# A change to a kernel

A Trainium2 kernel in raw Bass. Each change is traced through the code before it is run; then its result is given, and at the end why.

## The inputs

From the reference program:

~~~python
kernel_name = 'mk_flamingo_gated_d4_seqx_r4_b9c0dd'
~~~

The reference program's inputs, by name, type and shape:

~~~text
x: float32 [4, 1024, 256]
ctx_768: float32 [4, 77, 192]
mask_BxS2_bk0: bool [4, 77]
g_xattn: float32 [4]
g_ffn: float32 [4]
L0_xattn_ln_x_g: float32 [192]
L0_xattn_ln_x_b: float32 [192]
L0_xattn_ln_l_g: float32 [256]
L0_xattn_ln_l_b: float32 [256]
L0_xattn_qn_g: float32 [64]
L0_xattn_kn_g: float32 [64]
L0_xattn_Wq: float32 [256, 256]
L0_xattn_Wkv: float32 [512, 192]
L0_xattn_Wlkv: float32 [512, 256]
L0_xattn_Wo: float32 [256, 256]
L0_xattn_bo: float32 [256]
L0_ffn_router_w: float32 [256, 8]
L0_ffn_router_b: float32 [8]
L0_ffn_expert_w: float32 [8, 256, 256]
L0_ffn_expert_b: float32 [8, 256]
L1_xattn_Wq: float32 [256, 256]
L1_xattn_bq: float32 [256]
L1_xattn_Wk: float32 [192, 256]
L1_xattn_bk: float32 [256]
L1_xattn_Wv: float32 [192, 256]
L1_xattn_bv: float32 [256]
L1_xattn_Wo: float32 [256, 256]
L1_xattn_bo: float32 [256]
L1_ffn_gate_w: float32 [256, 8]
L1_ffn_w1: float32 [8, 256, 128]
L1_ffn_w2: float32 [8, 128, 256]
L1_ffn_w3: float32 [8, 256, 128]
L2_xattn_Wq: float32 [256, 1024]
L2_xattn_Wkv: float32 [192, 2048]
L2_xattn_Wproj: float32 [1024, 256]
L2_xattn_bproj: float32 [256]
L2_ffn_kernel: float32 [256, 256]
L2_ffn_bias: float32 [256]
L2_ffn_a: float32 [256, 16]
L2_ffn_b: float32 [16, 256]
L3_xattn_Wq: float32 [256, 256]
L3_xattn_bq: float32 [256]
L3_xattn_Wk: float32 [192, 256]
L3_xattn_bk: float32 [256]
L3_xattn_Wv: float32 [192, 256]
L3_xattn_bv: float32 [256]
L3_xattn_W1: float32 [256, 512]
L3_xattn_b1: float32 [512]
L3_xattn_W2: float32 [512, 256]
L3_xattn_b2: float32 [256]
L3_ffn_router_w: float32 [8, 256]
L3_ffn_w1: float32 [8, 256, 1024]
L3_ffn_b1: float32 [8, 1024]
L3_ffn_w2: float32 [8, 1024, 256]
L3_ffn_b2: float32 [8, 256]
~~~

## The kernel

This version passes the check below. Parts that the changes do not touch are left out, as marked.

~~~python
from contextlib import ExitStack, contextmanager
import concourse.bass as bass
from concourse import mybir
F32 = mybir.dt.float32
BF16 = mybir.dt.bfloat16
U8 = mybir.dt.uint8
U32 = mybir.dt.uint32
ALU = mybir.AluOpType
ACT = mybir.ActivationFunctionType
AX = mybir.AxisListType
P = 128
B, S, D = 4, 1024, 256
T = S // P
DK = D // P
BLK = 512
NB = S // BLK
TB = BLK // P
M = 77
# ... lines 19 to 21 left out
H0, DH0 = 4, 64
H1, DH1 = 16, 16
H2, DH2 = 16, 64
G = DK
HG = H1 // G
# ... lines 27 to 44 left out
def flamingo_kernel(nc, a, out, upto=8):
    ctx = ExitStack()
    with ctx:
        named = []
        def sb(name, shape, dt=F32, stack=ctx):
            named.append(name)
            name = name if stack is ctx else f"{name}_{len(named)}"
            return stack.enter_context(nc.sbuf_tensor(name, shape, dt))
# ... lines 53 to 55 left out
        def bank(i, n=512):
            return psum[:, 512 * i:512 * i + n]
# ... lines 58 to 64 left out
        def stage(name, count):
# ... lines 66 to 70 left out
                def _(sp):
                    sp.sem_clear(range(old[0].num, old[-1].num + 1))
# ... lines 73 to 76 left out
        ident = sb("ident", [P, P])
# ... lines 78 to 82 left out
        tg = sb("tg", [P, 8])
        neg_half = sb("neg_half", [P, 16])
        rank = sb("rank", [P, T, E])
# ... lines 86 to 92 stand in the diff
        prob = sb("prob", [P, B * T])
        taken = sb("taken", [P, E])
        x = sb("x", [P, T, D])
        xn = sb("xn", [P, T, D])
        xT = sb("xT", [P, DK, S])
# ... lines 98 to 107 left out
        w0_o = wsb("w0_o", [P, DK, D])
# ... lines 109 to 118 left out
        w2_q = wsb("w2_q", [P, DK, H2 * DH2])
        w2_kv = wsb("w2_kv", [P, 2, 2 * H2 * DH2])
        w2_o = wsb("w2_o", [P, H2 * DH2 // P, D])
# ... lines 122 to 138 left out
        def loaded(eng, group):
            eng.wait_ge(*loads[group])
# ... lines 141 to 145 left out
        with stage("prepare", 9) as (block, (zeroed, selected, tanhed, maxed, absmax, scaled,
# ... lines 147 to 179 left out
            def _(pool):
# ... lines 181 to 198 left out
                def choose(ap, op, value, base, pattern, mult):
                    pool.affine_select(out=ap, in_=ap, compare_op=op, fill=value, base=base, pattern=pattern,
                                       channel_multiplier=mult).then_inc(selected, 1)
                choose(ident[:, :], ALU.not_equal, 1.0, 0, [[-1, P]], 1)
                choose(upper[:, :], ALU.is_ge, 0.0, 0, [[1, P]], -1)
                choose(head_of_feature[:, :], ALU.is_ge, 0.0, 0, [[-DH1, HG]], 1)
# ... lines 205 to 211 stand in the diff
                pool.wait_ge(maxed, 1)
                pool.partition_all_reduce(kscale[:, 1:2], kscale[:, 0:1], P,
                                          bass.bass_isa.ReduceOp.max).then_inc(absmax, 1)
            @block.scalar
            def _(act):
                loaded(act, "cols")
                act.activation(tg[:, :], cols[:, COLS["gates"]:COLS["gates"] + 8], ACT.Tanh).then_inc(tanhed, 1)
            @block.vector
            def _(dve):
                dve.memset(zeros[:, :, :], 0.0).then_inc(cleared, 1)
# ... lines 222 to 244 left out
        def tiles_of(c):
            return range(c * TB, (c + 1) * TB)
        def tok(t):
            return slice(t * P, (t + 1) * P)
        def blk(c):
            return slice(c * BLK, (c + 1) * BLK)
# ... lines 251 to 285 left out
                def _(pe):
                    for c in range(NB):
                        for t in tiles_of(c):
                            pe.wait_ge(normed, T * (rounds - 1) + t + 1)
                            for k in range(DK):
                                pe.transpose(bank(DK * c + k)[:, tok(t % TB)], xn[:, t, tok(k)],
                                             ident[:, :]).then_inc(turned, 1)
# ... lines 293 to 302 left out
        def project_stage(name, o_tok, w, group, chunks, gate, c0=0, count=T):
            with stage(name, 4) as (block, (turned, evac, summed, updated)), ExitStack() as tmp:
                oT = sb("oT", [P, 2, chunks, P], stack=tmp)
# ... lines 306 to 327 left out
                def _(act):
                    for t in range(count):
                        act.wait_ge(turned, chunks * (t + 1))
                        if t >= 2:
                            act.wait_ge(summed, t - 1)
                        for i in range(per):
                            n = min(4, chunks - 4 * i)
                            act.activation(oT[:, t % 2, 4 * i:4 * i + n, :],
                                           bank(per * (t % 2) + i, n * P).rearrange("p (k q) -> p k q", q=P),
                                           ACT.Copy).then_inc(evac, 1)
                @block.vector
                def _(dve):
                    for t in range(count):
# ... lines 341 to 346 stand in the diff
                c_tok = sb("c_tok", [M, C], stack=tmp)
                c_nrm = sb("c_nrm", [M, C], stack=tmp)
# ... lines 349 to 384 left out
                def _(pool):
                    pool.wait_ge(stated, 2)
                    pool.tensor_scalar(rs[:, 0:1], mv[:, 1:2], EPS, None, ALU.add).then_inc(added, 1)
                    pool.wait_ge(added, 1)
                    pool.tensor_tensor(rs[:, 1:2], rs[:, 0:1], neg_half[0:M, 0:1], ALU.pow).then_inc(powed, 1)
                @block.tensor
                def _(pe):
                    pe.wait_ge(cs, 16)
                    pe.transpose(bank(0, M), c_tok[:, 0:P], ident[0:M, 0:M])
                    pe.transpose(bank(1, M)[0:C1, :], c_tok[:, P:C], ident[0:M, 0:M]).then_inc(turned, 1)
                    pe.wait_ge(normed, 1)
                    pe.transpose(bank(2, M), c_nrm[:, 0:P], ident[0:M, 0:M])
                    pe.transpose(bank(3, M)[0:C1, :], c_nrm[:, P:C], ident[0:M, 0:M]).then_inc(turned, 1)
                @block.scalar
                def _(act):
                    act.wait_ge(turned, 1)
                    act.activation(ctxT[:, 0, :], bank(0, M), ACT.Copy).then_inc(evac, 1)
                    act.activation(ctxT[0:C1, 1, :], bank(1, M)[0:C1, :], ACT.Copy).then_inc(evac, 1)
                    act.wait_ge(turned, 2)
                    act.activation(cnT[:, 0, :], bank(2, M), ACT.Identity, bias=col("ln_x_b", 0),
                                   scale=col("ln_x_g", 0)).then_inc(evac, 1)
                    act.activation(cnT[0:C1, 1, :], bank(3, M)[0:C1, :], ACT.Identity,
                                   bias=col("ln_x_b", 1)[0:C1, :], scale=col("ln_x_g", 1)[0:C1, :]).then_inc(evac, 1)
        NK0 = T + 1
        KEYS0 = S + M
        def key_rows(j):
            return P if j < T else M
# ... lines 412 to 422 stand in the diff
                @block.tensor
                def _(pe):
                    loaded(pe, "w0")
                    def turn_tile(j):
# ... lines 427 to 434 left out
                        mm.then_inc(turned, 1)
# ... lines 436 to 464 left out
                def _(act):
                    def evacuate(j):
# ... lines 467 to 469 left out
                        if j < T:
                            act.activation(qT[:, :, tok(j)], both[:, 0:DK, :], ACT.Identity,
                                           scale=col("qn_g"), bias=0.0)
                        for i in range(2):
                            r = slice(DH0 * i, DH0 * (i + 1))
                            op = act.activation(kT[r, i::2, j * P:j * P + n], both[r, DK:2 * DK, :], ACT.Identity,
                                                scale=col("kn_g")[r, :], bias=0.0)
                        op.then_inc(evac, 1)
                    for j in range(NK0):
                        n = key_rows(j)
                        lo = 0 if j < T else D
                        act.wait_ge(qk_done, j + 1)
                        if j >= 2:
# ... lines 483 to 490 stand in the diff
                    evacuate(NK0 - 2)
                    evacuate(NK0 - 1)
                @block.vector
                def _(dve):
                    def scale_tile(j):
# ... lines 496 to 498 left out
                        if j >= 2:
                            dve.wait_ge(turned, j - 1)
                        dve.tensor_tensor(qk[0:n, j % 2, h * DH0:].rearrange("p (h d) -> p h d", d=DH0),
                                          qk_bank(j)[0:n, h * DH0:].rearrange("p (h d) -> p h d", d=DH0),
                                          ri[0:n, j, h:].unsqueeze(2).to_broadcast([n, 2 * H0 - h, DH0]),
                                          ALU.mult).then_inc(normed, 1)
                    def bf_tile(j):
                        n = key_rows(j)
                        dve.wait_ge(evac, j + 1)
                        if j < T:
                            dve.tensor_copy(qTb[:, :, tok(j)], qT[:, :, tok(j)])
# ... lines 510 to 516 stand in the diff
                        dve.wait_ge(squared, j + 1)
                        dve.tensor_reduce(ss[0:n, j, h:], sq[0:n, j % 2, h * DH0:].rearrange("p (h d) -> p h d", d=DH0),
                                          AX.X, ALU.add).then_inc(summed, 1)
# ... lines 520 to 527 left out
                def _(pool):
                    for i in range(2):
                        pool.memset(kT[DH0 * (1 - i):DH0 * (2 - i), i::2, :], 0.0).then_inc(cleared, 1)
                    pool.wait_ge(cleared, 2)
                    for j in range(NK0):
                        n = key_rows(j)
                        h = 0 if j < T else H0
                        pool.wait_ge(summed, j + 1)
                        pool.tensor_scalar(fl[0:n, j, h:], ss[0:n, j, h:], 1.0 / DH0, 1e-16, ALU.mult,
                                           ALU.max).then_inc(floored, 1)
# ... lines 538 to 551 stand in the diff
                    return divmod(u, NB)
                def ring(u, j):
                    return bank(3 + (u * R + j + 1) % 3)
                @block.tensor
                def _(pe):
                    def score_max(u, q):
# ... lines 558 to 560 left out
                        if u * TB + q:
                            pe.wait_ge(maxed, u * TB + q)
# ... lines 563 to 578 left out
                    def turn_max(u):
                        pe.wait_ge(maxed, TB * (u + 1))
                        bank_free(u, -1)
                        for q in range(TB):
                            mm = pe.transpose(ring(u, -1)[0:1, tok(q)], mx[:, u % 2, q:q + 1], ident[:, :])
                        mm.then_inc(turned, 1)
                    def scores(u, j):
                        h, c = unit(u)
                        w = key_rows(j)
                        if j == 0:
                            pe.wait_ge(shifted, u + 1)
# ... lines 590 to 592 left out
                        pe.matmul(ring(u, j)[0:w, :], ones_bf[0:1, 0:w], shift[:, u % 2, :],
                                  start=False, stop=True).then_inc(sdone, 1)
                    def values(u, j):
                        h = unit(u)[0]
                        n = u * NK0 + j
                        w = key_rows(j)
# ... lines 599 to 609 stand in the diff
                    for n in range(UNITS * NK0 + 2):
                        u, j = divmod(n, NK0)
                        if u < UNITS:
                            scores(u, j)
# ... lines 614 to 620 left out
                def _(act):
                    for n in range(UNITS * NK0):
                        u, j = divmod(n, NK0)
                        w = key_rows(j)
# ... lines 625 to 631 stand in the diff
                def _(dve):
                    def find_shift(u):
                        for q in range(TB):
                            dve.wait_ge(scored, u * TB + q + 1)
                            dve.tensor_reduce(mx[:, u % 2, q:q + 1], psum[:, 0:KEYS0], AX.X,
                                              ALU.max).then_inc(maxed, 1)
                        dve.wait_ge(turned, u + 1)
                        dve.tensor_scalar(shift[:, u % 2, :], ring(u, -1)[0:1, :], -1.0, None,
                                          ALU.mult).then_inc(shifted, 1)
# ... lines 641 to 651 stand in the diff
                        if u + 1 < UNITS:
                            find_shift(u + 1)
                        outputs(u)
# ... lines 655 to 672 left out
        def moe0_stage():
            with stage("moe0", 10) as (block, (logged, centred, exped, step, weighted, turned, wt_ready,
# ... lines 675 to 722 left out
                def _(dve):
                    chain = chained(dve, step)
                    total, inverse, best, order, gate = (s1[:, i, :] for i in range(5))
# ... lines 726 to 847 left out
                    def update(t):
                        dve.wait_ge(down, PAIRS * (t + 1))
                        dve.scalar_tensor_tensor(out=x[:, t, :], in0=bank(5 + t % 2, D), scalar=tg[:, 5:6],
                                                 in1=x[:, t, :], op0=ALU.mult, op1=ALU.add).then_inc(updated, 1)
# ... lines 852 to 894 left out
                def _(act):
                    for i in range(G * NB):
                        g, c = divmod(i, NB)
                        act.wait_ge(q_done, i + 1)
                        act.activation(qT[:, g, blk(c)], bank(i % 2), ACT.Identity,
                                       bias=col(bq, g)).then_inc(q_evac, 1)
# ... lines 901 to 922 left out
                def _(pool):
                    for g in range(G):
                        pool.tensor_copy(vbig[:, :, g, DH1::DH1 + 1], head_of_row[:, :, :])
                    for i in range(G * NB):
                        g, c = divmod(i, NB)
                        pool.wait_ge(q_evac, i + 1)
                        pool.tensor_copy(qTb[:, g, blk(c)], qT[:, g, blk(c)])
        def small_shift_stage(name, qTb, kbdb, shift, clip):
            with stage(name, 5) as (block, (scored, maxed, capped, turned, shifted)), ExitStack() as tmp:
                mx = sb("mx", [P, T, H1], stack=tmp)
# ... lines 933 to 966 left out
                def _(act):
                    for c in range(NB):
                        act.wait_ge(turned, c + 1)
                        act.activation(shift[:, blk(c)], bank(6 + c)[0:H1, :], ACT.Copy,
                                       scale=-1.0).then_inc(shifted, 1)
# ... lines 972 to 974 left out
                pt = sb("pt", [P, NPT, BLK], stack=tmp)
                rc = sb("rc", [P, 2, TB, HG], stack=tmp)
# ... lines 977 to 1036 left out
        def clipped_attend_stage(name, qT, kbd, vbig, shift, o_tok):
            with stage(name, 7) as (block, (sdone, clipped, shifted, edone, pv, recd, ok)), ExitStack() as tmp:
                NPT = 4
                sc = sb("sc", [P, NPT, BLK], stack=tmp)
                pt = sb("pt", [P, NPT, BLK], stack=tmp)
                rc = sb("rc", [P, 2, TB, HG], stack=tmp)
# ... lines 1043 to 1049 left out
                def _(pe):
                    def scores(n):
# ... lines 1052 to 1059 left out
                    def values(n):
# ... lines 1061 to 1066 left out
                        for q in range(TB):
                            mm = pe.matmul(bank(4 + 2 * (u % 2) + q // 2)[:, VW * (q % 2):VW * (q % 2 + 1)],
                                           pt[0:w, n % NPT, tok(q)], vbig[0:w, ch, g, :],
                                           start=(ch == 0 and q % 2 == 0), stop=(ch == len(CH) - 1),
                                           skip_group_check=True)
# ... lines 1072 to 1078 left out
                def _(act):
                    for n in range(NB * N):
# ... lines 1081 to 1085 left out
                        act.activation(pt[0:w, n % NPT, :], sc[0:w, n % NPT, :], ACT.Exp,
                                       scale=float(DH1) ** -0.5).then_inc(edone, 1)
                @block.vector
                def _(dve):
# ... lines 1090 to 1104 left out
                    def subtract(n):
                        w = CH[where(n)[2]][1]
                        dve.wait_ge(clipped, n + 1)
                        dve.tensor_tensor(sc[0:w, n % NPT, :], sc[0:w, n % NPT, :], bank(2 + n % 2)[0:w, :],
                                          ALU.add).then_inc(shifted, 1)
                    for n in range(total):
                        w = CH[where(n)[2]][1]
                        dve.wait_ge(sdone, n + 1)
                        if n >= NPT:
                            dve.wait_ge(edone, n - NPT + 1)
# ... lines 1115 to 1118 left out
                        if n >= len(CH) + 3 and (n - 3) % len(CH) == 0:
                            normalise((n - 3) // len(CH) - 1)
                    subtract(total - 1)
# ... lines 1122 to 1128 stand in the diff
                    for j in range(KC2):
                        for kc, r in enumerate((P, C1)):
                            mm = pe.matmul(bank(j // 4)[:, (j % 4) * M:(j % 4 + 1) * M], w2_kv[0:r, kc, tok(j)],
                                           ctxT[0:r, kc, :], start=(kc == 0), stop=(kc == 1))
                    mm.then_inc(k_done, 1)
                    for i in range(2):
                        for kc, r in enumerate((P, C1)):
                            mm = pe.matmul(bank(2 + i)[0:M, :], ctxT[0:r, kc, :],
                                           w2_kv[0:r, kc, H2 * DH2 + 512 * i:H2 * DH2 + 512 * (i + 1)],
                                           start=(kc == 0), stop=(kc == 1))
                        mm.then_inc(v_done, 1)
                @block.scalar
# ... lines 1141 to 1251 stand in the diff
                @block.tensor
                def _(pe):
                    loaded(pe, "lora")
# ... lines 1255 to 1259 left out
                    for t in range(T):
                        if t >= 4:
                            pe.wait_ge(updated, t - 3)
# ... lines 1263 to 1268 left out
                def _(act):
                    for c in range(NB):
                        act.wait_ge(a_done, c + 1)
                        act.activation(lowT[:, c, :], bank(c)[0:16, :], ACT.Copy).then_inc(a_evac, 1)
                @block.vector
                def _(dve):
                    for t in range(T):
                        dve.wait_ge(summed, t + 1)
                        dve.scalar_tensor_tensor(out=x[:, t, :], in0=bank(2 + t % 4, D), scalar=tg[:, 6:7],
                                                 in1=x[:, t, :], op0=ALU.mult, op1=ALU.add).then_inc(updated, 1)
        def mlp3_stage(o_tok):
            with stage("mlp3", 6) as (block, (turned, evac, h_done, h_evac, summed, updated)), ExitStack() as tmp:
                oT = sb("oT", [P, DK, S], stack=tmp)
# ... lines 1282 to 1324 left out
                def _(dve):
                    for t in range(T):
                        dve.wait_ge(summed, t + 1)
                        dve.scalar_tensor_tensor(out=x[:, t, :], in0=bank(6 + t % 2, D), scalar=tg[:, 3:4],
                                                 in1=x[:, t, :], op0=ALU.mult, op1=ALU.add).then_inc(updated, 1)
# ... lines 1330 to 1335 left out
                before = sb("before", [P, T + 1, E], stack=tmp)
# ... lines 1337 to 1340 left out
                def _(sp):
                    sp.dma_start(residual.rearrange("(b t p) d -> b p t d", p=P, t=T)[bass.ds(b, 1)]
                                 .rearrange("o p t d -> p (o t) d"), x[:, :, :]).then_inc(saved, 16)
                    sp.wait_ge(saved, 16)
# ... lines 1345 to 1357 left out
                def _(act):
                    act.wait_ge(centred, 1)
                    act.activation(ex[:, :, :], lg[:, :, :], ACT.Exp).then_inc(exped, 1)
# ... lines 1361 to 1398 left out
                def _(pool):
                    pool.wait_ge(placed, 1)
                    for t in range(T):
                        pool.indirect_dma_start(out=slots_in, out_offset=bass.IndirectOffsetOnAxis(
                            ap=to[:, t:t + 1], axis=0), in_=xn[:, t, :], in_offset=None,
                            bounds_check=SLOTS - 1, oob_is_err=False).then_inc(sent, 16)
                    pool.wait_ge(sent, b * (16 * T) + 16 * T)
# ... lines 1406 to 1453 left out
                def _(act):
                    for n in range(2 * FC):
                        half, f = divmod(n, FC)
                        act.wait_ge(up_done, n + 1)
                        act.activation(hT[:, f, half * HALF:(half + 1) * HALF], bank(4 + n % 2, HALF), ACT.Gelu,
                                       bias=b1[:, f:f + 1]).then_inc(gelued, 1)
# ... lines 1460 to 1468 left out
        def expert_loads(sp, e, buf, loading):
            w1, w2, b1, b2, tk = buf
# ... lines 1471 to 1503 left out
                def _(pool):
                    pool.wait_ge(indexed, 1)
                    for t in range(T):
                        pool.indirect_dma_start(out=got[:, t, :], out_offset=None, in_=slots_out,
                                                in_offset=bass.IndirectOffsetOnAxis(ap=idx[:, t:t + 1], axis=0),
                                                bounds_check=SLOTS - 1, oob_is_err=True).then_inc(fetched[t], 16)
# ... lines 1510 to 1513 left out
        with nc.Fori(0, B) as b:
# ... lines 1515 to 1517 left out
            with ExitStack() as tmp:
                qT = sb("qT0", [P, DK, S], stack=tmp)
# ... lines 1520 to 1529 stand in the diff
            if upto > 2:
                norm_stage("norm2", bias_row="bo1")
                with ExitStack() as tmp:
# ... lines 1533 to 1538 left out
                norm_stage("norm3")
                moe1_stage()
# ... lines 1541 to 1557 stand in the diff
            if upto > 6:
                norm_stage("norm6", bias_row="b2_3")
                with ExitStack() as tmp:
# ... lines 1561 to 1571 left out
                    def _(sp):
                        sp.dma_start(out.rearrange("(b t p) d -> b p t d", p=P, t=T)[bass.ds(b, 1)]
                                     .rearrange("o p t d -> p (o t) d"), x[:, :, :]).then_inc(dumped, 16)
                        sp.wait_ge(dumped, 16)
                        for group in loads:
                            loaded(sp, group)
# ... lines 1578 to 1588 left out
                    def _(sp):
                        expert_loads(sp, 0, bufs[0], loading)
                        sp.wait_ge(loading, 16 * 5)
# ... lines 1592 to 1641 left out
~~~

## The check

Each version is built for the chip and then run in the instruction-level simulator with its race detector on. The run must end, and the outputs must be finite and agree with the reference within bounds. A version can fail by a data race, a semaphore race, a deadlock, NaN or inf, wrong values, a read of memory that it has not written, or a refusal by the build. The simulator fills memory that was never written with NaN and refuses most reads of bytes that still belong to an earlier tile.

## Change 1, to the kernel above

~~~diff
--- before.py
+++ after.py
@@ -86,7 +86,7 @@
         head_of_feature = sb("head_of_feature", [P, HG])
         head_of_row = sb("head_of_row", [P, len(CH), HG])
         pick_row = sb("pick_row", [H1, G, GM], BF16)
-        pick2 = sb("pick2", [H2, H2, M], BF16)
+        pick2 = sb("pick2", [2, 2, M], BF16)
         mask_col = sb("mask_col", [M, 1])
         mask_row = sb("mask_row", [1, M], BF16)
         slot = sb("slot", [P, B * T], U32)
@@ -205,7 +205,7 @@
                 choose(head_of_row[:, :, :], ALU.is_ge, 0.0, 0, [[P, len(CH)], [-M, HG]], 1)
                 choose(pick_row[:, :, :].rearrange("p g (h m) -> p g h m", m=M), ALU.not_equal, 1.0, 0,
                        [[-HG, G], [-1, HG], [0, M]], 1)
-                choose(pick2[:, :, :], ALU.not_equal, 1.0, 0, [[-1, H2], [0, M]], 1)
+                choose(pick2[:, :, :], ALU.not_equal, 1.0, 0, [[-1, 2], [0, M]], 1)
                 pool.wait_ge(selected, 6)
                 choose(head_of_feature[:, :], ALU.is_ge, 0.0, DH1 - 1, [[DH1, HG]], -1)
                 choose(head_of_row[:, :, :], ALU.is_ge, 0.0, M - 1, [[-P, len(CH)], [M, HG]], -1)
@@ -341,6 +341,29 @@
                         dve.wait_ge(summed, t + 1)
                         dve.scalar_tensor_tensor(out=x[:, c0 + t, :], in0=bank(6 + t % 2, D), scalar=tg[:, gate:gate + 1],
                                                  in1=x[:, c0 + t, :], op0=ALU.mult, op1=ALU.add).then_inc(updated, 1)
+        def project_T_stage(name, oT, w, group, chunks, gate):
+            with stage(name, 2) as (block, (summed, updated)):
+                @block.tensor
+                def _(pe):
+                    loaded(pe, group)
+                    for t in range(T):
+                        if t >= 4:
+                            pe.wait_ge(updated, t - 3)
+                        for k in range(chunks):
+                            mm = pe.matmul(bank(t % 4, D), oT[:, k, tok(t)], w[:, k, :],
+                                           start=(k == 0), stop=(k == chunks - 1))
+                        mm.then_inc(summed, 1)
+                @block.vector
+                def _(dve):
+                    for t in range(T):
+                        dve.wait_ge(summed, t + 1)
+                        dve.scalar_tensor_tensor(out=x[:, t, :], in0=bank(t % 4, D), scalar=tg[:, gate:gate + 1],
+                                                 in1=x[:, t, :], op0=ALU.mult, op1=ALU.add).then_inc(updated, 1)
+        def halves(h):
+            return (slice(64 * (h % 2), 64 * (h % 2) + 64), slice(64 - 64 * (h % 2), 128 - 64 * (h % 2)))
+        NPT = 4
+        def probs(n):
+            return xn[:, 2 * (n % NPT):2 * (n % NPT) + 2, :].rearrange("p t d -> p (t d)")
         def load_stage(b):
             with stage("load", 11) as (block, (xs, cs, ms, stated, added, powed, normed, masked, turned,
                                                evac, rep)), ExitStack() as tmp:
@@ -412,11 +435,12 @@
         def qkv0_stage(qT, kT, qTb, kTb, v_aug):
             with stage("qkv0", 11) as (block, (qk_done, v_done, squared, summed, floored, powed, normed, turned,
                                                evac, v_evac, cleared)), ExitStack() as tmp:
-                sq = sb("sq", [P, 2, 2 * D], stack=tmp)
+                sq = xn[:, 0:4, :].rearrange("p (i z) d -> p i (z d)", i=2)
+                qk = xn[:, 4:8, :].rearrange("p (i z) d -> p i (z d)", i=2)
                 ss = sb("ss", [P, NK0, 2 * H0], stack=tmp)
                 fl = sb("fl", [P, NK0, 2 * H0], stack=tmp)
                 ri = sb("ri", [P, NK0, 2 * H0], stack=tmp)
-                qk = sb("qk", [P, 2, 2 * D], stack=tmp)
+                v_pairs = v_aug[:, :, :, :].rearrange("p j (k i) (z d) -> p (j k) (i z) d", i=2, z=2)
                 QB = 3
                 def qk_bank(j):
                     return bank((0, 1, 6)[j % QB])
@@ -483,8 +507,8 @@
                             act.wait_ge(summed, j - 1)
                         act.activation(sq[0:n, j % 2, lo:], qk_bank(j)[0:n, lo:], ACT.Square).then_inc(squared, 1)
                         act.wait_ge(v_done, j + 1)
-                        act.activation(v_aug[0:n, j, :, 0:DH0],
-                                       bank(2 + j % 2, D)[0:n, :].rearrange("p (h d) -> p h d", d=DH0),
+                        act.activation(v_pairs[0:n, j * DK:(j + 1) * DK, 0::3, :],
+                                       bank(2 + j % 2, D)[0:n, :].rearrange("p (k i d) -> p k i d", i=2, d=DH0),
                                        ACT.Copy).then_inc(v_evac, 1)
                         if j >= 2:
                             evacuate(j - 2)
@@ -510,7 +534,7 @@
                         for i in range(2):
                             r = slice(DH0 * i, DH0 * (i + 1))
                             dve.tensor_copy(kTb[r, :, j * P:j * P + n], kT[r, i::2, j * P:j * P + n])
-                    dve.memset(v_aug[:, :, :, DH0:DH0 + 1], 1.0)
+                    dve.memset(v_pairs[:, :, 1:3, :], 1.0)
                     for j in range(NK0):
                         n = key_rows(j)
                         h = 0 if j < T else H0
@@ -538,14 +562,12 @@
                         pool.wait_ge(floored, j + 1)
                         pool.tensor_tensor(ri[0:n, j, h:], fl[0:n, j, h:], neg_half[0:n, h:2 * H0],
                                            ALU.pow).then_inc(powed, 1)
-        def attend0_stage(qT, kT, qTb, kTb, v_aug, o_tok):
+        def attend0_stage(qT, kT, qTb, kTb, v_aug, oT):
             with stage("attend0", 9) as (block, (scored, maxed, turned, shifted, sdone, edone, pv, ok,
                                                  recd)), ExitStack() as tmp:
                 mx = sb("mx", [P, 2, TB], stack=tmp)
                 shift = sb("shift", [1, 2, BLK], BF16, stack=tmp)
-                NPT = 4
-                pt = sb("pt", [P, NPT, BLK], stack=tmp)
-                rc = sb("rc", [P, 2, TB], stack=tmp)
+                rc = sb("rc", [P, BLK], stack=tmp)
                 UNITS = H0 * NB
                 R = NK0 + 1
                 def unit(u):
@@ -599,11 +621,8 @@
                         pe.wait_ge(edone, n + 1)
                         if j == 0 and u >= 2:
                             pe.wait_ge(ok, u - 1)
-                        for q in range(TB):
-                            mm = pe.matmul(bank(6 + u % 2)[:, q * (DH0 + 1):(q + 1) * (DH0 + 1)],
-                                           pt[0:w, n % NPT, tok(q)], v_aug[0:w, j, h, :],
-                                           start=(j == 0 and q == 0), stop=(j == NK0 - 1), skip_group_check=True)
-                        mm.then_inc(pv, 1)
+                        pe.matmul(bank(6 + u % 2), v_aug[0:w, j, h, :], probs(n)[0:w, :],
+                                  start=(j == 0), stop=(j == NK0 - 1)).then_inc(pv, 1)
                     for q in range(TB):
                         score_max(0, q)
                     turn_max(0)
@@ -625,7 +644,7 @@
                         act.wait_ge(sdone, n + 1)
                         if n >= NPT:
                             act.wait_ge(pv, n - NPT + 1)
-                        act.activation(pt[0:w, n % NPT, :], ring(u, j)[0:w, :], ACT.Exp,
+                        act.activation(probs(n)[0:w, :], ring(u, j)[0:w, :], ACT.Exp,
                                        scale=float(DH0) ** -0.5,
                                        bias=(mask_col[:, 0:1] if j == T else 0.0)).then_inc(edone, 1)
                 @block.vector
@@ -641,11 +660,10 @@
                     def outputs(u):
                         h, c = unit(u)
                         dve.wait_ge(pv, NK0 * (u + 1))
-                        o = bank(6 + u % 2, TB * (DH0 + 1)).rearrange("p (q d) -> p q d", d=DH0 + 1)
-                        dve.reciprocal(rc[:, u % 2, :].unsqueeze(2), o[:, :, DH0:DH0 + 1]).then_inc(recd, 1)
+                        mine, sums = halves(h)
+                        dve.reciprocal(rc[mine, :], bank(6 + u % 2)[sums, :]).then_inc(recd, 1)
                         dve.wait_ge(recd, u + 1)
-                        dve.tensor_tensor(o_tok[:, c * TB:(c + 1) * TB, h * DH0:(h + 1) * DH0], o[:, :, 0:DH0],
-                                          rc[:, u % 2, :].unsqueeze(2).to_broadcast([P, TB, DH0]),
+                        dve.tensor_tensor(oT[mine, h // 2, blk(c)], bank(6 + u % 2)[mine, :], rc[mine, :],
                                           ALU.mult).then_inc(ok, 1)
                     find_shift(0)
                     for u in range(UNITS):
@@ -1122,7 +1140,8 @@
                     normalise(NB * G - 1)
         KC2 = H2 * DH2 // P
         def kv2_stage(kT, kTb, v_aug):
-            with stage("kv2", 4) as (block, (k_done, k_evac, v_done, v_evac)):
+            with stage("kv2", 5) as (block, (k_done, k_evac, v_done, v_evac, cleared)):
+                v_pairs = v_aug[:, :, :].rearrange("p (k i) (z d) -> p k (i z) d", i=2, z=2)
                 @block.tensor
                 def _(pe):
                     loaded(pe, "w2")
@@ -1141,111 +1160,185 @@
                 def _(act):
                     act.wait_ge(k_done, 1)
                     for i in range(2):
-                        act.activation(kT[:, 4 * i:4 * i + 4, :], bank(i, 4 * M).rearrange("p (j m) -> p j m", m=M),
-                                       ACT.Copy).then_inc(k_evac, 1)
-                @block.vector
-                def _(dve):
-                    dve.memset(v_aug[:, :, DH2:DH2 + 1], 1.0)
+                        for p in range(2):
+                            r = slice(DH2 * p, DH2 * (p + 1))
+                            act.activation(kT[r, 8 * i + p:8 * i + 8:2, :],
+                                           bank(i, 4 * M)[r, :].rearrange("p (j m) -> p j m", m=M),
+                                           ACT.Copy).then_inc(k_evac, 1)
+                @block.vector
+                def _(dve):
                     for i in range(2):
                         dve.wait_ge(v_done, i + 1)
-                        dve.tensor_copy(v_aug[:, 8 * i:8 * i + 8, 0:DH2],
-                                        bank(2 + i)[0:M, :].rearrange("p (h d) -> p h d", d=DH2)).then_inc(v_evac, 1)
+                        dve.tensor_copy(v_pairs[0:M, 4 * i:4 * i + 4, 0::3, :],
+                                        bank(2 + i)[0:M, :].rearrange("p (k i d) -> p k i d", i=2, d=DH2)
+                                        ).then_inc(v_evac, 1)
                 @block.gpsimd
                 def _(pool):
-                    pool.wait_ge(k_evac, 2)
-                    pool.tensor_copy(kTb[:, :, :], kT[:, :, :])
-        def attend2_stage(c, qT, qTb, kT, kTb, v_aug, o_tok):
-            with stage("attend2", 12) as (block, (q_done, q_evac, q_bf, scored, maxed, turned, shifted, sdone,
-                                                  edone, pv, recd, ok)), ExitStack() as tmp:
-                mx = sb("mx", [P, TB, H2], stack=tmp)
-                shift = sb("shift", [H2, BLK], BF16, stack=tmp)
-                NPT = 2
-                pt = sb("pt", [M, NPT, BLK], stack=tmp)
-                rc = sb("rc", [P, 2, TB], stack=tmp)
-                HB = 4
-                def head(h):
-                    return slice(DH2 * (h % 2), DH2 * (h % 2) + DH2), h // 2
-                def heads_of(i):
-                    return range(2 * HB * (i % 2) + i // 2, 2 * HB * (i % 2) + i // 2 + 2 * HB, 2)
+                    for p in range(2):
+                        pool.memset(kT[DH2 * (1 - p):DH2 * (2 - p), p::2, :], 0.0).then_inc(cleared, 1)
+                    pool.wait_ge(cleared, 2)
+                    pool.memset(v_pairs[:, :, 1:3, :], 1.0).then_inc(cleared, 1)
+                    pool.memset(xn[:, :, :], 0.0).then_inc(cleared, 1)
+                    pool.wait_ge(cleared, 4)
+                    pool.wait_ge(k_evac, 4)
+                    for p in range(2):
+                        r = slice(DH2 * p, DH2 * (p + 1))
+                        pool.tensor_copy(kTb[r, :, :], kT[r, p::2, :]).then_inc(cleared, 1)
+                    pool.wait_ge(cleared, 6)
+        def attend2_stage(kT, kTb, v_aug):
+            with stage("attend2", 14) as (block, (q_done, q_evac, q_bf, scored, maxed, turned, shifted, sdone,
+                                                  edone, pv, recd, ok, summed,
+                                                  updated)), ExitStack() as tmp:
+                qT = sb("qT2", [P, 3, BLK], stack=tmp)
+                qTb = sb("qTb2", [P, 3, BLK], BF16, stack=tmp)
+                oT = sb("oT2", [P, KC2, BLK], stack=tmp)
+                mx = sb("mx", [P, TB, 2], stack=tmp)
+                shift = sb("shift", [2, BLK], BF16, stack=tmp)
+                rc = sb("rc", [P, BLK], stack=tmp)
+                UNITS = NB * KC2
                 @block.tensor
                 def _(pe):
-                    for j in range(KC2):
-                        if j >= 2:
-                            pe.wait_ge(q_evac, j - 1)
-                        for k in range(DK):
-                            mm = pe.matmul(bank(4 + j % 2), w2_q[:, k, tok(j)], xT[:, k, blk(c)],
-                                           start=(k == 0), stop=(k == DK - 1))
+                    def queries(u):
+                        c, k = divmod(u, KC2)
+                        if u:
+                            pe.wait_ge(q_evac, u)
+                        for kc in range(DK):
+                            mm = pe.matmul(bank(0), w2_q[:, kc, tok(k)], xT[:, kc, blk(c)],
+                                           start=(kc == 0), stop=(kc == DK - 1))
                         mm.then_inc(q_done, 1)
-                    pe.wait_ge(q_bf, KC2)
-                    for t in range(TB):
-                        for i in range(H2 // HB):
-                            n = t * (H2 // HB) + i
-                            if n >= 4:
-                                pe.wait_ge(maxed, n - 3)
-                            for s, h in enumerate(heads_of(i)):
-                                r, k = head(h)
-                                mm = pe.matmul(bank(i)[:, s * M:(s + 1) * M], qTb[r, k, tok(t)],
+                    def score_max(u):
+                        k = u % KC2
+                        pe.wait_ge(q_bf, u + 1)
+                        for i in range(2):
+                            r = halves(i)[0]
+                            if u:
+                                pe.wait_ge(maxed, 2 * (u - 1) + i + 1)
+                            for t in range(TB):
+                                mm = pe.matmul(bank(1 + i)[:, t * M:(t + 1) * M], qTb[r, u % 3, tok(t)],
                                                kTb[r, k, :], start=True, stop=True, skip_group_check=True)
                             mm.then_inc(scored, 1)
-                    pe.wait_ge(maxed, TB * (H2 // HB))
-                    for t in range(TB):
-                        mm = pe.transpose(bank(0)[0:H2, tok(t)], mx[:, t, :], ident[:, :])
-                    mm.then_inc(turned, 1)
-                    pe.wait_ge(shifted, 1)
-                    pe.wait_ge(q_evac, KC2)
-                    def scores(h):
-                        r, k = head(h)
-                        if h >= 2:
-                            pe.wait_ge(edone, h - 1)
-                        pe.matmul(bank(6 + h % 2)[0:M, :], kT[r, k, :], qT[r, k, :], start=True, stop=False)
-                        pe.matmul(bank(6 + h % 2)[0:M, :], pick2[:, h, :], shift[:, :], start=False,
+                    def turn_max(u):
+                        pe.wait_ge(maxed, 2 * (u + 1))
+                        if u:
+                            pe.wait_ge(shifted, u)
+                        for t in range(TB):
+                            mm = pe.transpose(bank(3)[0:2, tok(t)], mx[:, t, :], ident[:, :])
+                        mm.then_inc(turned, 1)
+                    def scores(u, i):
+                        k = u % KC2
+                        n = 2 * u + i
+                        if i == 0:
+                            pe.wait_ge(shifted, u + 1)
+                        if n >= 2:
+                            pe.wait_ge(edone, n - 1)
+                        pe.matmul(bank(4 + i)[0:M, :], kT[:, 2 * k + i, :], qT[:, u % 3, :], start=True, stop=False)
+                        pe.matmul(bank(4 + i)[0:M, :], pick2[:, i, :], shift[:, :], start=False,
                                   stop=True).then_inc(sdone, 1)
-                    def values(h):
-                        pe.wait_ge(edone, h + 1)
-                        if h >= 2:
-                            pe.wait_ge(ok, h - 1)
-                        for q in range(TB):
-                            mm = pe.matmul(bank(4 + h % 2)[:, q * (DH2 + 1):(q + 1) * (DH2 + 1)],
-                                           pt[:, h % NPT, tok(q)], v_aug[:, h, :], start=True, stop=True)
-                        mm.then_inc(pv, 1)
-                    for h in range(H2 + 1):
-                        if h < H2:
-                            scores(h)
-                        if h:
-                            values(h - 1)
+                    def values(u, i):
+                        n = 2 * u + i
+                        pe.wait_ge(edone, n + 1)
+                        if n >= 2:
+                            pe.wait_ge(ok, n - 1)
+                        if u >= KC2 and u % KC2 == 0:
+                            pe.wait_ge(updated, TB * (u // KC2))
+                        pe.matmul(bank(6 + i), v_aug[:, 2 * (u % KC2) + i, :], probs(n), start=True,
+                                  stop=True).then_inc(pv, 1)
+                    def project(c):
+                        pe.wait_ge(ok, 2 * KC2 * (c + 1))
+                        for t in tiles_of(c):
+                            if t % TB >= 2:
+                                pe.wait_ge(updated, t - 1)
+                            for k in range(KC2):
+                                mm = pe.matmul(bank(6 + t % 2, D), oT[:, k, tok(t % TB)], w2_o[:, k, :],
+                                               start=(k == 0), stop=(k == KC2 - 1))
+                            mm.then_inc(summed, 1)
+                    loaded(pe, "w2")
+                    queries(0)
+                    queries(1)
+                    score_max(0)
+                    turn_max(0)
+                    for u in range(UNITS):
+                        scores(u, 0)
+                        if u + 1 < UNITS:
+                            score_max(u + 1)
+                        scores(u, 1)
+                        if u and u % KC2 == 0:
+                            project(u // KC2 - 1)
+                        values(u, 0)
+                        if u + 2 < UNITS:
+                            queries(u + 2)
+                        if u + 1 < UNITS:
+                            turn_max(u + 1)
+                        values(u, 1)
+                    project(NB - 1)
                 @block.scalar
                 def _(act):
-                    for j in range(KC2):
-                        act.wait_ge(q_done, j + 1)
-                        act.activation(qT[:, j, :], bank(4 + j % 2), ACT.Copy).then_inc(q_evac, 1)
-                    for h in range(H2):
-                        act.wait_ge(sdone, h + 1)
-                        if h >= NPT:
-                            act.wait_ge(pv, h - NPT + 1)
-                        act.activation(pt[:, h % NPT, :], bank(6 + h % 2)[0:M, :], ACT.Exp,
-                                       scale=float(DH2) ** -0.5).then_inc(edone, 1)
-                @block.vector
-                def _(dve):
-                    for j in range(KC2):
-                        dve.wait_ge(q_evac, j + 1)
-                        dve.tensor_copy(qTb[:, j, :], qT[:, j, :]).then_inc(q_bf, 1)
-                    for t in range(TB):
-                        for i in range(H2 // HB):
-                            dve.wait_ge(scored, t * (H2 // HB) + i + 1)
-                            hs = heads_of(i)
-                            dve.tensor_reduce(mx[:, t, hs[0]:hs[-1] + 1:2],
-                                              bank(i, HB * M).rearrange("p (h m) -> p h m", m=M),
+                    def queries(u):
+                        act.wait_ge(q_done, u + 1)
+                        if u >= 3:
+                            act.wait_ge(sdone, 2 * (u - 2))
+                            act.wait_ge(q_bf, u - 2)
+                        act.activation(qT[:, u % 3, :], bank(0), ACT.Copy).then_inc(q_evac, 1)
+                    def shift_rows(u):
+                        act.wait_ge(turned, u + 1)
+                        if u:
+                            act.wait_ge(sdone, 2 * u)
+                        act.activation(shift[:, :], bank(3)[0:2, :], ACT.Copy, scale=-1.0).then_inc(shifted, 1)
+                    queries(0)
+                    queries(1)
+                    shift_rows(0)
+                    for u in range(UNITS):
+                        for i in range(2):
+                            n = 2 * u + i
+                            act.wait_ge(sdone, n + 1)
+                            if n >= NPT:
+                                act.wait_ge(pv, n - NPT + 1)
+                            act.activation(probs(n)[0:M, :], bank(4 + i)[0:M, :], ACT.Exp,
+                                           scale=float(DH2) ** -0.5).then_inc(edone, 1)
+                        if u + 2 < UNITS:
+                            queries(u + 2)
+                        if u + 1 < UNITS:
+                            shift_rows(u + 1)
+                @block.gpsimd
+                def _(pool):
+                    for u in range(UNITS):
+                        pool.wait_ge(q_evac, u + 1)
+                        if u >= 3:
+                            pool.wait_ge(scored, 2 * (u - 2))
+                        pool.tensor_copy(qTb[:, u % 3, :], qT[:, u % 3, :]).then_inc(q_bf, 1)
+                @block.vector
+                def _(dve):
+                    def largest(u):
+                        for i in range(2):
+                            dve.wait_ge(scored, 2 * u + i + 1)
+                            if u:
+                                dve.wait_ge(turned, u)
+                            dve.tensor_reduce(mx[:, :, i], bank(1 + i, TB * M).rearrange("p (t m) -> p t m", m=M),
                                               AX.X, ALU.max).then_inc(maxed, 1)
-                    dve.wait_ge(turned, 1)
-                    dve.tensor_scalar(shift[:, :], bank(0)[0:H2, :], -1.0, None, ALU.mult).then_inc(shifted, 1)
-                    for h in range(H2):
-                        dve.wait_ge(pv, h + 1)
-                        o = bank(4 + h % 2, TB * (DH2 + 1)).rearrange("p (q d) -> p q d", d=DH2 + 1)
-                        dve.reciprocal(rc[:, h % 2, :].unsqueeze(2), o[:, :, DH2:]).then_inc(recd, 1)
-                        dve.wait_ge(recd, h + 1)
-                        dve.tensor_tensor(o_tok[:, :, h * DH2:(h + 1) * DH2], o[:, :, 0:DH2],
-                                          rc[:, h % 2, :].unsqueeze(2).to_broadcast([P, TB, DH2]),
+                    def outputs(u, i):
+                        n = 2 * u + i
+                        mine, sums = halves(i)
+                        dve.wait_ge(pv, n + 1)
+                        if i == 0 and u >= KC2 and u % KC2 == 0:
+                            dve.wait_ge(summed, TB * (u // KC2))
+                        dve.reciprocal(rc[mine, :], bank(6 + i)[sums, :]).then_inc(recd, 1)
+                        dve.wait_ge(recd, n + 1)
+                        dve.tensor_tensor(oT[mine, u % KC2, :], bank(6 + i)[mine, :], rc[mine, :],
                                           ALU.mult).then_inc(ok, 1)
+                    def update(c):
+                        for t in tiles_of(c):
+                            dve.wait_ge(summed, t + 1)
+                            dve.scalar_tensor_tensor(out=x[:, t, :], in0=bank(6 + t % 2, D), scalar=tg[:, 2:3],
+                                                     in1=x[:, t, :], op0=ALU.mult, op1=ALU.add).then_inc(updated, 1)
+                    largest(0)
+                    for u in range(UNITS):
+                        if u + 1 < UNITS:
+                            largest(u + 1)
+                        if u and u % KC2 == 0:
+                            update(u // KC2 - 1)
+                        outputs(u, 0)
+                        outputs(u, 1)
+                    update(NB - 1)
         def lora_stage():
             with stage("lora", 4) as (block, (a_done, a_evac, summed, updated)), ExitStack() as tmp:
                 lowT = sb("lowT", [16, NB, BLK], stack=tmp)
@@ -1520,10 +1613,10 @@
                 kT = sb("kT0", [P, H0, KEYS0 + 3], stack=tmp)
                 qTb = sb("qTb0", [P, DK, S], BF16, stack=tmp)
                 kTb = sb("kTb0", [P, DK, KEYS0 + 3], BF16, stack=tmp)
-                v_aug = sb("v0", [P, NK0, H0, DH0 + 1], stack=tmp)
+                v_aug = sb("v0", [P, NK0, H0, 2 * DH0], stack=tmp)
                 qkv0_stage(qT, kT, qTb, kTb, v_aug)
-                attend0_stage(qT, kT, qTb, kTb, v_aug, xn)
-            project_stage("project0", xn, w0_o, "w0", DK, 0)
+                attend0_stage(qT, kT, qTb, kTb, v_aug, xT)
+            project_T_stage("project0", xT, w0_o, "w0", DK, 0)
             if upto > 1:
                 norm_stage("norm1")
                 moe0_stage()
@@ -1541,17 +1634,11 @@
             if upto > 4:
                 norm_stage("norm4", bias_row="bproj")
                 with ExitStack() as tmp:
-                    kT = sb("kT2", [P, KC2, M], stack=tmp)
+                    kT = sb("kT2", [P, H2, M], stack=tmp)
                     kTb = sb("kTb2", [P, KC2, M], BF16, stack=tmp)
-                    v_aug = sb("v2", [M, H2, DH2 + 1], stack=tmp)
-                    qT = sb("qT2", [P, KC2, BLK], stack=tmp)
-                    o_tok = sb("o2", [P, TB, H2 * DH2], stack=tmp)
+                    v_aug = sb("v2", [P, H2, 2 * DH2], stack=tmp)
                     kv2_stage(kT, kTb, v_aug)
-                    for c in range(NB):
-                        with ExitStack() as tmp2:
-                            qTb = sb("qTb2", [P, KC2, BLK], BF16, stack=tmp2)
-                            attend2_stage(c, qT, qTb, kT, kTb, v_aug, o_tok)
-                        project_stage("project2", o_tok, w2_o, "w2", KC2, 2, c * TB, TB)
+                    attend2_stage(kT, kTb, v_aug)
             if upto > 5:
                 norm_stage("norm5", bias_row="bias2")
                 lora_stage()
~~~

### Trace

1. Hunks in order.
- `pick2` shrinks to `[2, 2, M]`, and its `choose` pattern becomes `[[-1, 2], [0, M]]`.
- New `project_T_stage` (banks 0-3, `summed`, `updated`), `halves`, outer `NPT = 4`, and `probs(n)` over `xn`.
- qkv0: `sq` and `qk` become views of `xn`; `v_pairs` is a view of `v_aug`, with 64 value and 64 ones columns per head.
- attend0: probabilities in `xn`, one matmul per key tile into bank 6+u%2, single-buffered `rc`, output to `oT` (xT).
- kv2: `kT` per head with zero halves, five semaphores, `xn` cleared.
- attend2: rewritten over 16 units, banks 0-7, 14 semaphores.
- Main body: v0 `[P, 9, 4, 128]`, kT2 `[P, 16, 77]`, v2 `[P, 16, 128]`; one attend2 call.

2. Does `pick2` select the right row? Row p, block i gets 1.0 where p - i = 0, so block i has ones on row i. `shift` is `[2, BLK]`, row i being head i of the pair. Its zero fill lies in left-out lines.

3. Do the qkv0 views fit? `xn[:, 0:4, :]` with i=2 gives `[P, 2, 512]`; `qk` takes tiles 4-7, so they are disjoint. In `v_pairs` a pair of heads is four 64-blocks: value, ones, ones, value. `0::3` picks 0 and 3, `1:3` the ones. ACT writes 0 and 3 for rows 0:n while DVE memsets 1 and 2: disjoint bytes. Strides merge (j 512, k 256; i 128, z 64). For j=8, n=77, and attend0 reads only `[0:w]`, w=77.

4. attend0. `v_aug[0:w, j, h, :]` is `[w, 128]`, `probs(n)[0:w, :]` `[w, 512]`, output `[128, 512]`: one bank exactly. Even h: values on partitions 0-63, sums on 64-127, matching `halves(0)`. Odd h is reversed and also matches. The slot n%4 is rewritten after `pv >= n-3`, the increment of n-4. Bank 6+u%2 is restarted at j=0 after `ok >= u-1`. The reciprocal reads PSUM at partition 64 and writes SBUF at 0; the multiply has one PSUM and one SBUF input, both on `mine`. The Trainium skill's PSUM page allows one tensor input from PSUM, so this is legal.

5. Is the single `rc` safe? For even u, reciprocal u+1 overwrites `rc[mine, :]` that multiply u read. Both are DVE instructions in its FIFO, and `find_shift(u+2)` between them waits for `turned`, which depends on later DVE reductions. The read-after-write is guarded by `recd >= u+1`. The remaining case is the last units, a write behind an earlier read on one in-order engine; low risk.

6. xT as output: attend0 reads qT, kT, qTb, kTb, not xT. `project_T_stage` uses bank t%4; t=4 waits `updated >= 1`, t=7 waits 4. Right bank each time.

7. kv2. Key tile j holds heads 2j and 2j+1. ACT with i=1, p=1 writes `kT[64:128, 9:16:2]`, heads 9, 11, 13, 15, from bank 1. Pool zeroes `kT[64:128, 0::2]` and `kT[0:64, 1::2]`, never the bytes ACT writes. k_evac totals 4 and the pool waits 4. `cleared` goes 2, 4, 6, each wait after its own issues. DVE writes `v_pairs[0:M, ..., 0::3, :]`, the pool blocks 1:3: disjoint.

8. Which rows of v2 are written? Value blocks: rows 0-76 only. Ones blocks: all 128. But `values` reads `v_aug[:, 2 * (u % KC2) + i, :]` over 128 rows, against `probs(n)` over 128 rows. Rows 77-127 of probs are zero from `pool.memset(xn[:, :, :], 0.0)`, and ACT writes only `[0:M, :]`. The product is 0 times whatever v2's value rows 77-127 hold: harmless if finite, NaN if never written.

9. What lies under v2? Assuming stack allocation from the same base: kT2 4928 B, kTb2 1232 B, so v2 covers roughly offsets 6160-14352. qT0 covers 0-8192, fully written for all partitions and 1024 columns. kT0 follows; the rest is roughly its first 1540 elements: head 0 rows 64-127 memset whole, rows 0-63 written to column 1100, head 1 columns 0 to about 435 written on rows 64-127 and memset below. Rows 77-127 were all written with finite data in the first pass. Stages between (moe0, moe1, left out) may have put other data there; bf16 pairs or small integers read as fp32 stay finite. Stage boundaries order it. So NaN is not expected, though this rests on the allocator.

10. attend2 starts. PE: queries 0; queries 1 waits q_evac 1; score_max(0) waits q_bf 1; turn_max(0) waits maxed 2. ACT: queries 0, 1, shift_rows(0) on turned 1. scores(0,0) waits shifted 1. score_max(1) waits q_bf 2, maxed 1 and 2. values(0,0) waits edone 1; queries(2) waits q_evac 2; turn_max(1) waits maxed 4, which `largest(1)` gives after scored 3, 4 and turned 1. No cycle.

11. Slot reuse. qT slot u%3: ACT waits sdone 2(u-2) and q_bf u-2, both ending unit u-3. qTb: pool waits scored 2(u-2). `shift`: sdone 2u. `mx`: turned u. Bank 3: shifted u. Bank 4+i: edone n-1. Bank 1+i: maxed 2(u-1)+i+1. Does the last scores(15) see qT? score_max(15) waited q_bf 16, and the pool copy waited q_evac 16, so it does.

12. Middle trip u=8. PE: scores(8,0), score_max(9), scores(8,1), project(0) on ok 16, which outputs(7,1) gives. Project tiles 2, 3 wait updated 1, 2. DVE: largest(9) needs turned 9, issued in trip 7; then update(0), then outputs(8,0) with summed 4. values(8,0) waits updated 4 before bank 6. ACT exp 17 needs pv 14, given in trip 6. Last: project(1) on ok 32; t=6 waits updated 5. Correct.

13. Row tiles: head 0 rows 0-63 go to bank 1, head 1 rows 64-127 to bank 2, so different half-row tiles never share a bank. Scores use full zero-padded kT, so the other head of qT adds zero. The pick2 matmul adds to the same bank in PE order.

14. Space: v0 grows 9072 B, while the 8192 B `sq`+`qk` or `pt` goes; about 57 KB in all. Old attend2 needed 65200 B for its main tensors alone, so the peak falls. Semaphore names count 14 and 5, as declared.

15. Forecast: waits, banks and head layout agree on every trip. The riskiest access is the full-height read of v2 in `values`; its stale rows meet zeros from `pool.memset(xn[:, :, :], 0.0)` and lie on bytes that qT0 and kT0 wrote. A pass is expected; failing that, NaN from those rows.

Verdict before the run: it passes the check (chance of passing: 68 in 100).

### Result

The version failed with a data race.

~~~text
RaceCondition: Single-core race (core 0)
WRITE(rc_52) without proper synchronization with prior op READ(rc_52) which is DVE instruction #168, but this WRITE is only synchronized with DVE instructions through #167.
Prior Instruction I-1666 : DVE TensorTensor wait:S[stage_0_8]>=7 out=[dt.float32@xT_set+132096:[[2048, 64], [1, 512]]] in=[dt.float32@psum_set+265216:[[4096, 64], [1, 512]], dt.float32@rc_52_set+32768:[[512, 64], [1, 512]]] op=AluOpType.mult  update:S[stage_0_7]++1
Current Instruction I-1668 : DVE Reciprocal wait:S[stage_0_6]>=72 out=[dt.float32@rc_52_set+32768:[[512, 64], [1, 512]]] in=[dt.float32@psum_set+3584:[[4096, 64], [1, 512]]]  update:S[stage_0_8]++1
~~~

## Trying a fix

Step 5 named this remaining case and waved it off. `S[stage_0_6]>=72` is `pv` for u=7; multiply #168 of u=6 still reads `rc_52`, and `recd` orders only through #167. The second reciprocal needs `ok >= u`; attend2 alternates halves, so its `recd` waits cover reuse.

~~~diff
--- before.py
+++ after.py
@@ -661,4 +661,6 @@
                         h, c = unit(u)
                         dve.wait_ge(pv, NK0 * (u + 1))
+                        if u:
+                            dve.wait_ge(ok, u)
                         mine, sums = halves(h)
                         dve.reciprocal(rc[mine, :], bank(6 + u % 2)[sums, :]).then_inc(recd, 1)
~~~

Each multiply increments `ok` once, so `ok >= u` holds exactly when the multiply of unit u-1 has finished with `rc`. That multiply stands earlier in the same queue and waits for nothing later, so no deadlock arises. No space or semaphore is added. The remaining risk is a fault that this one hid, chiefly the full-height read of `v_aug` in `attend2_stage`, whose value rows 77 to 127 no printed line of `kv2_stage` writes. Chance of passing: 75 in 100.

The patched version read memory that it had not written, or went out of bounds.

~~~text
RuntimeError: Attempt to read data for sbuf tensor v2_104 (id: 118) accessed memory that's potentially conflicting with
  - gT_97 (line 52, 
~~~

### A second try, on top of the first

The first try's cause held: the `rc` race is gone, and a second fault that it hid now shows. The message, cut after `(line 52, `, says that a read of `v2_104` met bytes still belonging to `gT_97`, an earlier tile from left-out lines. In `kv2_stage` the value blocks `0::3` are written only for `v_pairs[0:M]`, with M = 77; the ones blocks alone cover 128 rows. `values` in `attend2_stage` reads `v_aug[:, 2 * (u % KC2) + i, :]`, so value rows 77 to 127 are stale, and zeroing `xn` cannot make that read legal. The change's `[P, H2, 2 * DH2]` shape and full-height read set it off. Only 77 keys exist, so both matmul operands must stop at M, as attend0 stops at `w`. Clearing the rows would also serve, with more writes and waits.

~~~diff
--- before.py
+++ after.py
@@ -1244,5 +1244,5 @@
                         if u >= KC2 and u % KC2 == 0:
                             pe.wait_ge(updated, TB * (u // KC2))
-                        pe.matmul(bank(6 + i), v_aug[:, 2 * (u % KC2) + i, :], probs(n), start=True,
+                        pe.matmul(bank(6 + i), v_aug[0:M, 2 * (u % KC2) + i, :], probs(n)[0:M, :], start=True,
                                   stop=True).then_inc(pv, 1)
                     def project(c):
~~~

Rows 0 to 76 of both operands are fully written: values by `tensor_copy`, ones by the pool's `memset`, probabilities by the exponential. The dropped rows contributed only products with zero, and the output keeps 128 partitions for values and sums. No wait, count or space total changes. The other printed reads in `attend2_stage` cover written bytes, including the zero halves of `kT`. A race or wrong value later in attend2, hidden so far, remains possible. Chance of passing: 85 in 100.

The patched version passed the check.

The run confirms both edits together for the simulator (the patched version was not run on a chip). The first edit alone was refused, and the second was not run alone. They cure both refusals. "Both matmul operands must stop at M" is too strong, as clearing the rows would serve too. The dropped products were zero only if the stale values were finite. The full-height read goes, so no printed read needs the `xn` clear in kv2.

## Why change 1 failed

The message gives the first rule: between two DVE instructions, issue order does not order a write after an earlier read. Before the change, `rc[:, u % 2, :]` gave adjacent units different slots. With one slot, `find_shift(u + 1)` still stands before `outputs(u)` for u up to 6, and its waits cover the earlier multiply; at u=7 `if u + 1 < UNITS` is false and nothing stands between.

The second rule is the check's own: a matmul may not read bytes that still belong to an earlier tile, whatever zero they are multiplied by. Before the change v2 was `[M, H2, DH2 + 1]`, with no rows past those written.

On a chip, the Trainium skill's VectorE page has a held model that settles the first pair: the multiply's PSUM input starts in quadrant 2, the reciprocal's in quadrant 0, so the reciprocal is held until earlier Vector instructions finish. That is a model; not run on a chip.

The trace in hindsight. Step 5 raised the right suspicion and then closed it with "a write behind an earlier read on one in-order engine; low risk". That took issue order as completion order. It even named "the last units". Tracing u=7 against `if u + 1 < UNITS:` and noting that units 6 and 7 share h=3 would have shown the unguarded pair. Step 15's claim that the waits agree "on every trip" is false for the same pair.

Steps 8, 9 and 15 found the second fault's read, the value rows 77-127 of v2, but asked only whether the bytes were finite. The check also asks whose bytes they are, and the first try's run refused the read as conflicting with a later tile than qT0 and kT0, `gT_97`. The patched version no longer reads those rows.

Step 14 is wrong: the old attend2 tensors sum to 48816 B, 54224 B with its temporaries, not 65200. Printed attend0 now needs 56928 B, so the peak of these two stages grows by 2704 B, not falls. This caused no failure.

To carry over. When a double-buffered scratch tile becomes single, list for each loop trip, the last above all, the semaphore wait that covers the previous reader. A wait inside a call guarded by `u + 1 < UNITS` is gone on the final trip, and issue order on DVE does not satisfy this checker. When a read grows taller, check that its own tile's rows were written; a zero in the other operand does not excuse it.
